# Two transformer layers: experts, rotary attention with distance bias, decay recurrence, output

A Trainium2 kernel in raw Bass, and a series of changes to it. Each change is traced through the code, then its result is given.

The kernel runs as consecutive blocks (`prepare`, `experts`, `project`, `attend`, `recur`, `finish`), each with one instruction stream per engine, ordered by counted semaphores. In `attend`, 32 iterations (8 head pairs by 4 batches) each handle 16 tiles of 128 query rows, 8 for each of two heads, held in slots 0 and 1. A tile passes from PE (`scores`) to the vector engine (`bias_max`), the scalar engine (`exp`), GPSIMD (`low`) and `sp` (`lo_turn`); `turn`, `by_v`, `out` and `scale_share` finish it. The leads `LS`, `LE` and `LT` say how many tiles ahead of step `u` each stage works. Between its transposes `sp` also loads the next iteration's `QS`, `KS` and `KL`, the value rows, and, once per head pair, four parts of each bias table `TB[s]`, counted on `qk_in`, `v_in` and `tab_in`.

## The inputs

The reference program's inputs, by name, type and shape:

~~~text
L0_attn_x: float32 [4, 1024, 128]
L0_attn_qkv_w: float32 [3072, 128]
L0_attn_out_w: float32 [128, 1024]
L0_attn_bias_p: float32 [16, 1, 1]
L0_attn_bias_a: float32 [16, 1, 1]
L0_attn_rope_freqs: float32 [32]
L0_ffn_attn_nw: float32 [128]
L0_ffn_attn_nb: float32 [128]
L0_ffn_wg: float32 [128, 8]
L0_ffn_inter_w: float32 [8, 128, 512]
L0_ffn_inter_b: float32 [8, 512]
L0_ffn_output_w: float32 [8, 512, 128]
L0_ffn_output_b: float32 [8, 128]
L0_ffn_res_inter_w: float32 [128, 512]
L0_ffn_res_inter_b: float32 [512]
L0_ffn_res_output_w: float32 [512, 128]
L0_ffn_res_output_b: float32 [128]
L0_ffn_res_coef: float32 [128, 2]
L1_attn_q_w: float32 [128, 128]
L1_attn_k_w: float32 [128, 128]
L1_attn_v_w: float32 [128, 128]
L1_attn_o_w: float32 [128, 128]
L1_attn_cs_w1: float32 [32, 128]
L1_attn_cs_b1: float32 [32]
L1_attn_cs_w2: float32 [16, 32]
L1_attn_cs_b2: float32 [16]
L1_attn_decay_params: float32 [16, 8]
L1_ffn_gate_W: float32 [8, 128]
L1_ffn_gate_b: float32 [8]
L1_ffn_wi_W: float32 [512, 128]
L1_ffn_wi_b: float32 [512]
L1_ffn_wo_W: float32 [128, 512]
L1_ffn_wo_b: float32 [128]
L1_ffn_lora_A: float32 [8, 4, 128]
L1_ffn_lora_B: float32 [8, 512, 4]
~~~

## The kernel

This version passes the check below. Parts that the changes do not touch are left out, as marked.

~~~python
from contextlib import ExitStack
import math
import concourse.bass as bass
from concourse import mybir
ALU = mybir.AluOpType
ACT = mybir.ActivationFunctionType
AX_X = mybir.AxisListType.X
F32 = mybir.dt.float32
BF16 = mybir.dt.bfloat16
I32 = mybir.dt.int32
U32 = mybir.dt.uint32
P = 128
B, S, D = 4, 1024, 128
NT = B * S // P
BT = S // P
H, DH = 16, 64
G = H // 2
E, F, R = 8, 512, 4
FT = F // P
CAP = B * S // E
SCALE = 1.0 / math.sqrt(DH)
ER = E * R
NZ = E + ER
NV = BT
RING = 4
DMA = 16
CH = 512
MAGIC = 12582912.0
# ... lines 29 to 31 left out
TAB = 2 * S - P
FLEN = 2 * S
# ... lines 34 to 66 left out
def prepare(nc, K, io, sb, ps, sem):
# ... lines 68 to 87 left out
    ZQ = E * CAP * D // P // 4
    Z = sb("zeros", [P, ZQ])
# ... lines 90 to 100 left out
    CT = CH // P
    NR = NT // CT
    X, XN, A, AT = K.XN, K.XN, K.SACC, sb("a_t", [P, B * S])
# ... lines 104 to 107 left out
    NW = NT - NV
# ... lines 109 to 118 left out
    COUNT_JOB = 2
    W_JOBS = 6
# ... lines 121 to 124 left out
    def take_out(act, j):
        act.wait_ge(o_ready, j + 1)
        act.copy(K.G0[:, j * CT:j * CT + CT, :], op[j % 2][:]).then_inc(o_out, 1)
# ... lines 128 to 130 left out
    with nc.Block() as block:
# ... lines 132 to 159 left out
        def _(g):
# ... lines 161 to 195 left out
            for t in range(NT):
                g.indirect_dma_start(out=K.disp, out_offset=bass.IndirectOffsetOnAxis(scatter_idx[:, t:t + 1], 0),
                                     in_=A[:, t, :], in_offset=None, bounds_check=E * CAP - 1,
                                     oob_is_err=False).then_inc(scat, DMA)
        @block.vector
        def _(v):
# ... lines 202 to 364 left out
        def _(act):
# ... lines 366 to 383 left out
            for n, (kind, b) in enumerate(turns):
                dst = K.XNT if kind == "xn" else AT
                act.wait_ge(tr_ready, n + 1)
                rows = dst[:, b * S:b * S + S]
                act.copy(rows if kind == "a" else rows[:, ::-1], tp[n % 2][:]).then_inc(tr_out, 1)
                for t in v_tiles(n):
                    v_high(t)
# ... lines 391 to 448 left out
def experts(nc, K, io, sb, ps, sem):
# ... lines 450 to 458 left out
    COS, SIN = K.COS, K.SIN
# ... lines 460 to 471 left out
    CT = CAP // P
    TABLE_JOB = E - 3
    w1, w2, dx = K.w1, K.w2, K.dx
    with nc.Block() as block:
        @block.sync
        def _(sp):
            sp.dma_start(b1[:], io["inter_b"]).then_inc(bias_in, DMA)
            sp.dma_start(b2[:], io["output_b"].rearrange("e d -> (e d)").partition_broadcast(P)).then_inc(bias_in, DMA)
            sp.dma_start(b2r[:], io["res_output_b"].partition_broadcast(P)).then_inc(bias_in, DMA)
            for i in range(P // (DH // 2)):
                sp.dma_start(freq[32 * i:32 * i + 32, :], io["freqs"].rearrange("(p o) -> p o", o=1)).then_inc(fr_in, DMA)
            for r in range(2):
                sp.dma_start(K.wqk[r][:], io["wqk"][r]).then_inc(K.wqk_in[r], DMA)
            sp.dma_start(bp[:], io["bias_p"]).then_inc(bp_in, DMA)
            sp.dma_start(ba[:], io["bias_a"]).then_inc(bp_in, DMA)
            for e in range(E):
                sp.wait_ge(o_out, e + 1)
                sp.dma_start(K.eout[bass.ts(e, CAP), :].rearrange("(c p) d -> p c d", p=P), eo[e % 2][:]).then_inc(e_wr[e % 2], DMA)
                if e + RING < E:
                    load_expert(sp, K, io, e + RING)
                    load_rows(sp, K, e + RING)
                if e == TABLE_JOB + 1:
                    sp.wait_ge(f_ready, 1)
                    sp.dma_start(K.fscr, dist[:]).then_inc(f_wr, DMA)
            sp.wait_ge(f_wr, DMA)
        @block.gpsimd
        def _(g):
            g.iota(pos[:], pattern=[[1, S]], base=0, channel_multiplier=0,
                   allow_small_or_imprecise_dtypes=True).then_inc(pos_made, 1)
            g.iota(dist[:], pattern=[[1, FLEN]], base=-(S - 1), channel_multiplier=0,
                   allow_small_or_imprecise_dtypes=True).then_inc(pos_made, 1)
            g.memset(half_pi[:], math.pi / 2).then_inc(pos_made, 1)
            g.memset(one_col[:], 1.0).then_inc(pos_made, 1)
            g.memset(sign[:], 1.0).then_inc(pos_made, 1)
            for h in range(2):
                g.wait_ge(pos_made, 5 + h)
                g.memset(sign[h * DH:h * DH + DH // 2, :], -1.0).then_inc(pos_made, 1)
        @block.tensor
        def _(pe):
            def turn(e):
                pe.wait_ge(K.d_in[e % RING], DMA * (e // RING + 1))
                if e >= 2:
                    pe.wait_ge(dt_out, e - 1)
                for c in range(CT):
                    mm = pe.transpose(tp[e % 2][:, c * P:c * P + P], dx[e % RING][:, c, :], K.ident[:])
                mm.then_inc(dt_ready, 1)
# ... lines 518 to 545 left out
        def _(act):
            act.wait_ge(bias_in, 3 * DMA)
            for e in range(E):
                for i in range(FT):
                    act.wait_ge(h_ready, FT * e + i + 1)
                    if e >= 2 and i == 0:
                        act.wait_ge(o_ready, e - 1)
                    act.activation(hT[e % 2][:, i, :], hp[i][:], ACT.Gelu_apprx_tanh, bias=b1[:, e, i:i + 1]).then_inc(h_out, 1)
                if e == TABLE_JOB:
                    act.wait_ge(sin_arg, 1)
                    for k in range(2):
                        step = 1 - 2 * k
                        act.activation(SIN[:, k, :], ang[:, ::step], ACT.Sin, scale=sign[:, 0:1]).then_inc(sin_out, 1)
                        act.activation(COS[:, k, :], tn[:, ::step], ACT.Sin, bias=half_pi[:, 0:1], scale=-1.0).then_inc(sin_out, 1)
                    act.wait_ge(ln_arg, 1)
                    act.activation(dist[:], dist[:], ACT.Ln, bias=one_col[0:H, 0:1], scale=ba[:, 0:1]).then_inc(ln_out, 1)
        @block.vector
        def _(v):
# ... lines 564 to 601 left out
            for e in range(E):
# ... lines 603 to 605 left out
                if e < B:
                    residual(e)
                elif e == B:
                    angles()
                    distances()
# ... lines 611 to 616 left out
def project(nc, K, io, sb, ps, sem):
    qk_ready, pair, turned = sem("qk_ready"), sem("pair"), sem("rope_turned")
    hi_ready, lo_ready, qk_wr = sem("hi_ready"), sem("lo_ready"), [sem(f"qk_wr{s}") for s in range(4)]
    gath, mixed, mix_ready, g0_ready = sem("gathered"), sem("moe_scaled"), sem("mix_ready"), sem("g0_ready")
    COS, SIN = K.COS, K.SIN
# ... lines 622 to 626 left out
    NC = S // CH
    XNT = K.XNT
# ... lines 629 to 632 left out
    NJ = B * NC
    LEAD = 2
# ... lines 635 to 642 left out
    def rope(v, gi, j):
        c, s, r = j % NC, j % 2, j % 4
        cs = slice(c * CH, c * CH + CH)
        q4 = pp[s][:].rearrange("p (k w) c -> p k w c", w=2)
        v.wait_ge(qk_ready, gi * NJ + (j + 1))
        v.tensor_tensor(q4[:, :, 1, :], q4[:, :, 1, :], SIN[:, :, cs], ALU.mult).then_inc(turned, 1)
        v.tensor_tensor(t1[s][:], q4[:, :, 0, :], COS[:, :, cs], ALU.mult).then_inc(turned, 1)
        v.wait_ge(lo_ready, gi * NJ + max(j, 1))
        v.wait_ge(turned, gi * (2 * NJ) + 2 * (j + 1))
        v.tensor_tensor(rq[r][:], q4[:, :, 1, :], t1[s][:], ALU.add).then_inc(pair, 1)
    def hi_part(act, gi, j):
        s = j % 4
        act.wait_ge(pair, gi * NJ + (j + 3))
        act.wait_ge(qk_wr[s], gi * (DMA * NJ // 4) + (DMA * (j // 4) + 1))
        act.copy(parts[s][:, 0::2, :], rq[s][:]).then_inc(hi_ready, 1)
# ... lines 658 to 666 left out
    with nc.Block() as block:
        @block.sync
        def _(sp):
            with sp.Fori(0, G // 2 - 1) as gh:
                for r in range(2):
                    sp.wait_ge(qk_ready, gh * (2 * NJ) + (r + 1) * NJ)
                    sp.dma_start(wqk[r][:], io["wqk"][bass.ds(gh * 2 + (r + 2), 1)].rearrange("o p k m -> (o p) k m")).then_inc(wqk_in[r], DMA)
            for s in range(4):
                sp.wait_ge(qk_wr[s], DMA * NJ // 4 + 1)
            for s in range(2):
                load_scores_in(sp, K, 0, s)
                for k in range(4):
                    load_table(sp, K, 0, s, k)
        @block.gpsimd
        def _(g):
            def gather(t):
                g.indirect_dma_start(out=K.MOE[:, t, :], out_offset=None, in_=K.eout,
                                     in_offset=bass.IndirectOffsetOnAxis(K.gather_idx[:, t:t + 1], 0),
                                     bounds_check=E * CAP - 1, oob_is_err=False).then_inc(gath, DMA)
            def mix(b):
                n = slice(b * BT, b * BT + BT)
                g.tensor_tensor(K.MOE[:, n, :], K.MOE[:, n, :], last_axis(K.coef_moe[:, n], D), ALU.mult).then_inc(mixed, 1)
            def mix_in(b):
                n = slice(b * BT, b * BT + BT)
                g.wait_ge(mixed, b + 1)
                g.tensor_tensor(K.G0[:, n, :], K.G0[:, n, :], K.MOE[:, n, :], ALU.add).then_inc(mix_ready, 1)
            for gi in range(G):
                for j, b, c in jobs():
                    lo_part(g, gi, j)
                    n = gi * NJ + j
                    if n == 0:
                        for s in range(2):
                            g.wait_ge(K.e_wr[s], DMA * E // 2)
                    if n < 3 * NT // 2:
                        if n % 3 < 2:
                            gather(n // 3 * 2 + n % 3)
                    elif n % 2 == 0:
                        k = (n - 3 * NT // 2) // 2
                        if k == 0:
                            g.wait_ge(gath, DMA * NT)
                        (mix, mix_in)[k % 2](k // 2)
        @block.vector
        def _(v):
            for _ in range(2):
                v.nop().then_inc(pair, 1)
            v.nop().then_inc(lo_ready, LEAD + 1)
            with v.Fori(0, G) as gi:
                for j, b, c in jobs():
                    rope(v, gi, j)
        @block.scalar
        def _(act):
            for s in range(4):
                act.nop().then_inc(qk_wr[s], 1)
            def step(gi, u, there):
                if there(u + LEAD):
                    hi_part(act, gi, u + LEAD)
                if there(u):
                    write(act, gi, u)
            run_jobs(act, step)
            act.wait_ge(mix_ready, B)
            act.activation(K.G0[:], K.G0[:], ACT.Silu).then_inc(g0_ready, 1)
            for s in range(4):
                act.wait_ge(qk_wr[s], G * (DMA * NJ // 4) + 1)
        @block.tensor
        def _(pe):
            with pe.Fori(0, G // 2) as gh:
                for r in range(2):
                    pe.wait_ge(wqk_in[r], gh * DMA + DMA)
                    for j, b, c in jobs():
                        s = j % 2
                        pe.wait_ge(pair, gh * (2 * NJ) + (r * NJ + j + 1))
                        x, lo = XNT[:, b * S:b * S + S], c * CH
                        for i in range(4):
                            rows = x[:, S - lo - CH:S - lo][:, ::-1] if i < 2 else x[:, lo:lo + CH]
                            mm = pe.matmul(pp[s][:, i, :], wqk[r][:, i, :], rows, start=True, stop=True)
                        mm.then_inc(qk_ready, 1)
def load_scores_in(sp, K, ix, s):
    q = K.qkscr[bass.ds(ix % B * G + ix // B, 1)].rearrange("o p k c -> (o p) k c")
    rows = slice(s * DH, s * DH + DH)
    sp.dma_start(K.QS[s][0:DH, :], q[rows, 0, :]).then_inc(K.qk_in[s], DMA)
    sp.dma_start(K.QS[s][DH:P, :], q[rows, 1, :]).then_inc(K.qk_in[s], DMA)
    sp.dma_start(K.KS[s][0:DH, :], q[rows, 2, :]).then_inc(K.qk_in[s], DMA)
    sp.dma_start(K.KS[s][DH:P, :], q[rows, 2, :]).then_inc(K.qk_in[s], DMA)
    sp.dma_start(K.QX[s][DH:P, :], q[rows, 0, :]).then_inc(K.qk_in[s], DMA)
    for c in range(2):
        cols = slice(c * CH, c * CH + CH)
        sp.dma_start(K.KL[s][c * DH:c * DH + DH, cols], q[rows, 3, cols]).then_inc(K.qk_in[s], DMA)
def load_table(sp, K, g, s, k):
    n = TAB // 4
    tab = bass.AP(tensor=K.fscr.tensor, offset=(g * 2 + s) * FLEN + k * n, ap=[[1, P], [1, n]])
    sp.dma_start(K.TB[s][:, k * n:k * n + n], tab).then_inc(K.tab_in[s], DMA)
def attend(nc, K, io, sb, ps, sem):
    qk_in, tab_in = K.qk_in, K.tab_in
    v_in, wo_in = [sem(f"av_in{s}") for s in range(2)], sem("aw_in")
    s_ready, biased, exped = sem("s_ready"), sem("biased"), sem("exped")
    turned, hi_act, hi_dve = sem("turned"), sem("hi_by_act"), sem("hi_by_dve")
    low_made, lo_in = sem("low_made"), [sem(f"lo_in{i}") for i in range(4)]
    pv_ready, ot_ready, op_ready, zeroed = sem("pv_ready"), [sem(f"ot_ready{c}") for c in range(2)], sem("op_ready"), sem("acc_zeroed")
    scaled, added, add_begun = sem("scaled"), sem("added"), sem("add_begun")
    recip = sem("recip")
    QS, QX, KS, KL, TB = K.QS, K.QX, K.KS, K.KL, K.TB
    VV = [sb(f"v_hi_lo{s}", [P, BT, 2 * DH], BF16) for s in range(2)]
    WO = sb("wo_rows", [P, H, P])
    SB = [sb(f"scores{i}", [P, S]) for i in range(2)]
    NP, NL = 4, 4
    PR = [sb(f"probs{i}", [P, S]) for i in range(NP)]
    LQ = [sb(f"probs_lo{i}", [P, S], BF16) for i in range(NL)]
    ident16 = sb("ident_bf16", [P, P], BF16)
    PT = sb("probs_t_hi", [P, 2 * BT, BT, P], BF16)
    LO = sb("probs_t_lo", [P, 2 * BT, BT, P], BF16)
    WB = sb("wo_parts", [P, 2, H, P], BF16)
    OH = [sb(f"out_t_hi{i}", [P, CH], BF16) for i in range(2)]
    OL = [sb(f"out_t_lo{i}", [P, CH], BF16) for i in range(2)]
    SH = sb("share", [P, 4, D])
    ot_hi, wo_ready = [sem(f"ot_hi{c}") for c in range(2)], sem("wo_ready")
    neg_max, row_sum = sb("neg_max", [P, 16]), sb("row_sum", [P, 16])
    inv = sb("inv_sum", [P, 16])
    gate = sb("wait_holder", [P, 2])
    sp_ = [ps(f"score_ps{i}", [P, S]) for i in range(2)]
    tp = [ps(f"turn_ps{i}", [P, BT, P], BF16) for i in range(2)]
    ov = [ps(f"pv_ps{i}", [P, 4, P]) for i in range(2)]
    PRB = [PR[i][:].bitcast(BF16)[:, 1::2] for i in range(NP)]
    def by_dve(n):
        return n % 2 == 1
    def copied(eng, it, n):
        if by_dve(n):
            eng.wait_ge(hi_dve, at(it, BT, (n + 1) // 2))
        else:
            eng.wait_ge(hi_act, at(it, BT, n // 2 + 1))
    NI = B * G
    U = 2 * BT
    LV = 2
    LS, LE, LT = LV + 12, LV + 11, LV + 9
    HI_STEPS, V_STEPS, OUT_STEP, PROJ_STEP = 4, 6, 6, 7
    def run(eng, step):
        for u in range(-LS, 0):
            step(0, u, lambda x: 0 <= x < U)
        with eng.Fori(0, NI - 1) as it:
            for u in range(U):
                step(it, u, lambda x: True)
        for u in range(U):
            step(NI - 1, u, lambda x: x < U)
    def at(it, n, add):
        return it * n + add
    with nc.Block() as block:
        LOADS = (BT - 2, U - 2)
        @block.sync
        def _(sp):
            def load_v(ix, s):
                row = H * 2 * DH
                v = bass.AP(tensor=K.vscr.tensor, offset=(ix % B) * (BT * P * row) + ((ix // B) * 2 + s) * (2 * DH),
                            ap=[[row, P], [P * row, BT], [1, 2 * DH]])
                sp.dma_start(VV[s][:], v).then_inc(v_in[s], DMA)
            def lo_turn(it, n):
                r = n % U
                sp.wait_ge(low_made, at(it, U, n + 1))
                if n % BT == 0 and not (isinstance(it, int) and it == 0):
                    sp.wait_ge(pv_ready, at(it, 2, n // BT - 1))
                sp.sem_inc(add_begun, 1)
                sp.dma_start(LO[:, r, :, :], LQ[n % NL][:], transpose=True).then_inc(lo_in[n % NL], DMA)
            def units(g, b, last=False):
                it = g * B + b
                for n in range(U):
                    lo_turn(it, n)
                    s = n // BT
                    if n % BT == 2 and not (isinstance(it, int) and it == 0):
                        sp.wait_ge(op_ready, at(it, 4, 2 * (s + 1) - 4))
                        load_v(it, s)
                    if n in LOADS and not (last and b == B - 1):
                        s = LOADS.index(n)
                        sp.wait_ge(s_ready, at(it, U, BT * (s + 1)))
                        sp.wait_ge(biased, at(it, U, BT * (s + 1)))
                        load_scores_in(sp, K, it + 1, s)
                    if LOADS[0] < n <= LOADS[0] + 4 and b == B - 1 and not last:
                        load_table(sp, K, g + 1, 0, n - LOADS[0] - 1)
                    k = (n - LOADS[1] - 1) % U
                    if k < 4 and n > LOADS[1] and b == B - 1 and not last:
                        load_table(sp, K, g + 1, 1, k)
                    elif k < 4 and n < BT and b == 0 and not (isinstance(it, int) and it == 0):
                        load_table(sp, K, g, 1, k)
            for s in range(2):
                load_v(0, s)
            sp.dma_start(WO[:], io["wo2"].rearrange("h p m -> p h m")).then_inc(wo_in, DMA)
            for b in range(B):
                units(0, b)
            with sp.Fori(1, G - 1) as g:
                for b in range(B):
                    units(g, b)
            for b in range(B):
                units(G - 1, b, last=True)
        @block.tensor
        def _(pe):
            halves = [slice(c * CH, c * CH + CH) for c in range(2)]
            def scores(it, n):
                s, k = n // BT % 2, n // U
                if n % BT == 0:
                    pe.wait_ge(qk_in[s], at(it, 7 * DMA, 7 * DMA * (k + 1)))
                if not (isinstance(it, int) and it == 0 and n < 2):
                    pe.wait_ge(biased, at(it, U, n - 1))
                q = slice(n % BT * P, n % BT * P + P)
                for cs in halves:
                    pe.matmul(sp_[n % 2][:, cs], QS[s][:, q], KS[s][:, cs], start=True, stop=False)
            def low_keys(n):
                s = n // BT % 2
                for i in range(2):
                    q = slice((n + i) % BT * P, (n + i) % BT * P + P)
                    for c, cs in enumerate(halves):
                        rows = slice(c * DH, c * DH + DH)
                        mm = pe.matmul(sp_[i][:, cs], (QS, QX)[c][s][rows, q], KL[s][rows, cs], start=False, stop=True)
                    mm.then_inc(s_ready, 1)
            def turn(it, n):
                pe.wait_ge(exped, at(it, U, n + 1))
                if not (isinstance(it, int) and it == 0 and n < 2):
                    copied(pe, it, n - 2)
                for k in range(BT):
                    mm = pe.transpose(tp[n % 2][:, k, :], PRB[n % NP][:, k * P:k * P + P], ident16[:])
                mm.then_inc(turned, 1)
            def by_v(it, hh, j):
                h = hh % 2
                if j == 0:
                    pe.wait_ge(v_in[h], at(it, DMA, DMA * (hh // 2 + 1)))
                    copied(pe, it, BT * hh + BT - 2)
                    copied(pe, it, BT * hh + BT - 1)
                if j == HI_STEPS:
                    for i in range(NL):
                        pe.wait_ge(lo_in[i], at(it, DMA * U // NL, DMA * BT // NL * (hh + 1)))
# ... lines 893 to 895 left out
                for k in range(j % 2 * 4, j % 2 * 4 + 4):
                    if j < HI_STEPS:
                        r = BT * h + 4 * i
                        mm = pe.matmul(ov[i][:], VV[h][:, k, :], PT[:, r:r + 4, k, :], start=(k == 0),
                                       stop=False, skip_group_check=True)
                    else:
                        for c in range(2):
                            r = BT * h + 4 * c
                            mm = pe.matmul(ov[c][c * DH:c * DH + DH], VV[h][:, k, 0:DH], LO[:, r:r + 4, k, :],
                                           start=False, stop=(k == BT - 1), skip_group_check=True)
                if j == V_STEPS - 1:
                    mm.then_inc(pv_ready, 1)
            def out(it, hh):
                w = it // B * 2 + hh % 2
                pe.wait_ge(wo_ready, 2)
                w_hi, w_lo = [WB[:, i, bass.ds(w, 1), :].rearrange("p o m -> p (o m)") for i in range(2)]
                for c in range(2):
                    pe.wait_ge(ot_ready[c], at(it, 2, hh + 1))
                    for k in range(4):
                        q = slice(k * P, k * P + P)
                        pe.matmul(ov[c][:, k, :], OH[c][:, q], w_hi, start=(k == 0), stop=False, skip_group_check=True)
                        pe.matmul(ov[c][:, k, :], OH[c][:, q], w_lo, start=False, stop=False, skip_group_check=True)
                        mm = pe.matmul(ov[c][:, k, :], OL[c][:, q], w_hi, start=False, stop=True, skip_group_check=True)
                    mm.then_inc(op_ready, 1)
            def step(it, u, there):
                n = u + LV
                pair = there(u + LS) and (u + LS) % 2 == 0
                if pair:
                    scores(it, u + LS)
                if there(u + LT):
                    turn(it, u + LT)
                if pair:
                    scores(it, u + LS + 1)
                    low_keys(u + LS)
                if there(n) and n % BT == PROJ_STEP:
                    out(it, n // BT)
                if there(n) and n % BT < V_STEPS:
                    by_v(it, n // BT, n % BT)
            pe.wait_ge(zeroed, 2)
            run(pe, step)
        @block.vector
        def _(v):
            def bias_max(it, n):
                s, t = n // BT % 2, n % BT
                v.wait_ge(s_ready, at(it, U, n + 1))
                if t == 0:
                    v.wait_ge(tab_in[s], (it + n // U) // B * (4 * DMA) + 4 * DMA)
                if not (isinstance(it, int) and it == 0 and n < 2):
                    v.wait_ge(exped, at(it, U, n - 1))
                j = t * P
                v.memset(gate[:, n % 2:n % 2 + 1], 0.0)
                v.tensor_tensor_reduce(SB[n % 2][:], sp_[n % 2][:], TB[s][:, j:j + S], -1.0, 3.0e38,
                                       ALU.add, ALU.min, neg_max[:, n % 16:n % 16 + 1]).then_inc(biased, 1)
            def invert(it, hh):
                h = hh % 2
                v.wait_ge(exped, at(it, U, BT * (hh + 1)))
                v.wait_ge(scaled, at(it, 4, 2 * hh + 2))
                v.reciprocal(inv[:, BT * h:BT * h + BT], row_sum[:, BT * h:BT * h + BT]).then_inc(recip, 1)
# ... lines 954 to 958 left out
            def untile(it, n):
                if n % BT == 1 and not (isinstance(it, int) and it == 0 and n < U):
                    v.wait_ge(pv_ready, at(it, 2, n // BT - 1))
                v.wait_ge(turned, at(it, U, n + 1))
                v.tensor_copy(PT[:, n % U, :, :], tp[n % 2][:]).then_inc(hi_dve, 1)
            def take_out(it, hh):
                v.wait_ge(pv_ready, at(it, 2, hh + 1))
                v.tensor_copy(OH[1][:], ov[1][:].rearrange("p t q -> p (t q)")).then_inc(ot_hi[1], 1)
                for c in range(2):
                    v.wait_ge(ot_hi[c], at(it, 2, hh + 1))
                    v.tensor_tensor(OL[c][:], ov[c][:].rearrange("p t q -> p (t q)"), OH[c][:],
                                    ALU.subtract).then_inc(ot_ready[c], 1)
            def scale_share(it, hh):
                h = hh % 2
                v.wait_ge(recip, at(it, 2, hh + 1))
                v.wait_ge(op_ready, at(it, 4, 2 * hh + 1))
                v.wait_ge(added, at(it, 2, hh + 1))
                v.tensor_tensor(SH[:], ov[0][:], last_axis(inv[:, BT * h:BT * h + 4], D), ALU.mult).then_inc(scaled, 1)
                v.wait_ge(op_ready, at(it, 4, 2 * hh + 2))
                v.wait_ge(scaled, at(it, 4, 2 * hh + 2))
                for k in range(4):
                    row = (it % B) * BT + 4 + k
                    acc = K.SACC[:, row, :] if isinstance(row, int) else K.SACC[:, bass.ds(row, 1), :].rearrange("p o d -> p (o d)")
                    ins = v.scalar_tensor_tensor(out=acc, in0=ov[1][:, k, :], scalar=inv[:, BT * h + 4 + k:BT * h + 5 + k],
                                                 in1=acc, op0=ALU.mult, op1=ALU.add)
                ins.then_inc(scaled, 1)
            def step(it, u, there):
                n = u + LV
                hh, j = n // BT, n % BT
                if isinstance(it, int) and it == 0 and u == 4 - LS:
                    split_wo()
                if there(n) and j == OUT_STEP:
                    take_out(it, hh)
                if there(u + LS):
                    bias_max(it, u + LS)
                if there(n) and j == HI_STEPS:
                    invert(it, hh)
                if there(n) and j == PROJ_STEP:
                    scale_share(it, hh)
                if there(u + LT) and by_dve(u + LT):
                    untile(it, u + LT)
            v.memset(K.SACC[:], 0.0).then_inc(zeroed, 1)
            v.tensor_copy(ident16[:], K.ident[:]).then_inc(zeroed, 1)
            v.nop().then_inc(scaled, 2)
            run(v, step)
        @block.scalar
        def _(act):
            def exp(it, n):
                act.wait_ge(biased, at(it, U, n + 1))
                if not (isinstance(it, int) and it == 0 and n < NP):
                    act.wait_ge(turned, at(it, U, n - NP + 1))
                    act.wait_ge(low_made, at(it, U, n - NP + 1))
                m = n % 16
                if n % BT == 0 and not (isinstance(it, int) and it == 0 and n < U):
                    act.wait_ge(recip, at(it, 2, n // BT - 1))
                act.activation(PR[n % NP][:], SB[n % 2][:], ACT.Exp, bias=neg_max[:, m:m + 1], scale=-1.0,
                               accum_out=row_sum[:, m:m + 1]).then_inc(exped, 1)
            def untile(it, n):
                if n % BT == 0 and not (isinstance(it, int) and it == 0 and n < U):
                    act.wait_ge(pv_ready, at(it, 2, n // BT - 1))
                act.wait_ge(turned, at(it, U, n + 1))
                act.copy(PT[:, n % U, :, :], tp[n % 2][:]).then_inc(hi_act, 1)
            def take_out(it, hh):
                act.wait_ge(pv_ready, at(it, 2, hh + 1))
                act.copy(OH[0][:], ov[0][:].rearrange("p t q -> p (t q)")).then_inc(ot_hi[0], 1)
            def step(it, u, there):
                n = u + LV
                if there(n) and n % BT == OUT_STEP:
                    take_out(it, n // BT)
                if there(u + LE):
                    exp(it, u + LE)
                if there(u + LT) and not by_dve(u + LT):
                    untile(it, u + LT)
            run(act, step)
        @block.gpsimd
        def _(g):
            def low(it, n):
                g.wait_ge(exped, at(it, U, n + 1))
                if not (isinstance(it, int) and it == 0 and n < NL):
                    g.wait_ge(lo_in[n % NL], at(it, DMA * U // NL, DMA * (n // NL)))
                g.tensor_tensor(LQ[n % NL][:], PR[n % NP][:], PRB[n % NP], ALU.subtract).then_inc(low_made, 1)
            def add_share(it, h):
                g.wait_ge(scaled, at(it, 4, 2 * h + 3))
                g.sem_inc(add_begun, 1)
                row = (it % B) * BT
                acc = K.SACC[:, row:row + 4, :] if isinstance(row, int) else K.SACC[:, bass.ds(row, 4), :]
                g.tensor_tensor(acc, acc, SH[:], ALU.add).then_inc(added, 1)
            def step(it, u, there):
                if there(u + LT):
                    low(it, u + LT)
                if there(u) and u % BT == BT - 2:
                    add_share(it, u // BT)
            g.wait_ge(zeroed, 1)
            g.nop().then_inc(added, 1)
            run(g, step)
def recur(nc, K, io, sb, ps, sem):
# ... lines 1055 to 1068 left out
    ZL = sb("z_rows", [P, NT, NZ])
# ... lines 1070 to 1077 left out
    QT, KT = sb("q_t", [P, 2, S]), sb("k_t", [P, 2, S])
    C1, LAM = sb("cs_hidden", [D // 4, S]), sb("lam", [P, 2, S])
    SC, WT = sb("state", [P, 2, S]), sb("q_state", [P, 2, S])
# ... lines 1081 to 1083 left out
    FE = 8
    N = B * FE
    X, XN, X1, XNT = K.X, K.XN, K.X, K.XNT
    JOBS = [("turn", 0), ("turn", 1), ("c1", 0), ("c1", 1), ("k", 0), ("k", 1), ("c2", 0), ("c2", 1),
            ("q", 0), ("q", 1), ("z", 0)]
    NA = len(JOBS)
    FIRST = 8
    AT = [(0, 2), (2, 4), (4, 5), (5, 6), (6, 7), (7, 8), (8, 10), (10, 11)]
# ... lines 1092 to 1096 left out
    with nc.Block() as block:
        @block.sync
        def _(sp):
            def load_x(b):
                sp.dma_start(X[:, b * BT:b * BT + BT, :],
                             io["x"][b].rearrange("(t p) d -> p t d", p=P)).then_inc(x_in[min(b, 1)], DMA)
            load_x(0)
            for dst, src in ((wq[:], io["q_w"]), (wk[:], io["k_w"]), (c1w[:], io["cs_w1"]),
                             (c2w[:], io["cs_w2"]), (c1b[:], io["cs_b1"]), (c2b[:], io["cs_b2"])):
                sp.dma_start(dst, src).then_inc(w_in, DMA)
            sp.dma_start(base[:], io["decay"]).then_inc(w_in, DMA)
            for b in range(1, B):
                load_x(b)
            sp.dma_start(wv[:], io["v_w"]).then_inc(vo_in, DMA)
            sp.dma_start(wo[:], io["o_w"]).then_inc(vo_in, DMA)
            sp.dma_start(wz[:], io["wz"]).then_inc(wz_in, DMA)
            sp.dma_start(gb[:], io["gate_b"].partition_broadcast(P)).then_inc(wz_in, DMA)
            for dst, src in ((lbf[0:ER, :], io["lora_b"]), (lbf[ER:2 * ER, :], io["lora_b"]), (lbf[2 * ER:3 * ER, :], io["lora_b"]),
                             (K.wi[:], io["wi"]),
                             (K.wo1[:], io["wo_t"].rearrange("(i p) d -> p i d", p=P)),
                             (K.wib[:], io["wi_b"]), (K.wob[:], io["wo_b"].partition_broadcast(P))):
                sp.dma_start(dst, src).then_inc(K.fin_in, DMA)
            sp.wait_ge(K.fin_in, 7 * DMA)
        @block.vector
        def _(v):
# ... lines 1122 to 1166 left out
            v.wait_ge(x_in[0], DMA)
            first = slice(0, BT)
            ch.link(v.tensor_tensor(prod[0][:], K.SACC[:, first, :], K.G0[:, first, :], ALU.mult))
            ch.link(v.tensor_tensor(X1[:, first, :], X[:, first, :], prod[0][:], ALU.add))
# ... lines 1171 to 1270 left out
        def _(pe):
            def made_rows(n):
# ... lines 1273 to 1275 left out
                for c in range(2):
                    half = slice(c * CH, c * CH + CH)
                    mm = pe.matmul(pj[n % 2][:, half], wv[:, f, :], XNT[:, b * S + c * CH:b * S + c * CH + CH],
                                   start=True, stop=True)
                mm.then_inc(made, 1)
            def aux(b, i):
# ... lines 1282 to 1287 left out
                if kind == "turn":
                    if c == 0:
                        pe.wait_ge(xn_ready, b + 1)
                    for k in range(4):
                        mm = pe.transpose(dst[:, k * P:k * P + P], XN[:, b * BT + 4 * c + k, :], K.ident[:])
                elif kind == "c1":
                    pe.wait_ge(aux_out, job_end(b, "turn", c))
                    mm = pe.matmul(dst[0:D // 4, :], c1w[:], x, start=True, stop=True)
                elif kind == "c2":
                    pe.wait_ge(aux_out, job_end(b, "c1", c))
                    mm = pe.matmul(dst[:], c2w[:], C1[:, c * CH:c * CH + CH], start=True, stop=True)
                elif kind == "z":
                    for t in range(BT):
                        mm = pe.matmul(dst[:, t * NZ:t * NZ + NZ], XNT[:, (b * BT + t) * P:(b * BT + t + 1) * P], wz[:],
# ... lines 1302 to 1331 left out
def finish(nc, K, io, sb, ps, sem):
# ... lines 1333 to 1336 left out
    ZT = sb("z_t_parts", [3 * ER, B * S], BF16)
    z_up = sem("z_up")
    hT = [sb(f"fhid{i}", [P, FT, CH]) for i in range(2)]
    Y = [sb(f"y{i}", [P, 4, D]) for i in range(2)]
    pb = [ps(f"fin_ps{i}", [P, CH]) for i in range(8)]
    NJ = NT // 4
    with nc.Block() as block:
        @block.sync
        def _(sp):
            for j in range(NJ):
                sp.wait_ge(x2_ready, j + 1)
                b, t = j // 2, 4 * (j % 2)
                sp.dma_start(io["out"][b].rearrange("(t p) d -> p t d", p=P)[:, t:t + 4, :],
                             K.X[:, 4 * j:4 * j + 4, :]).then_inc(out_wr, DMA)
            sp.wait_ge(out_wr, DMA * NJ)
        @block.gpsimd
        def _(g):
            for j in range(NJ):
                g.wait_ge(mixed, j + 1)
                n = slice(4 * j, 4 * j + 4)
                g.tensor_tensor(K.X[:, n, :], K.X[:, n, :], K.S1[:, n, :], ALU.add).then_inc(x2_ready, 1)
        @block.tensor
        def _(pe):
# ... lines 1360 to 1364 left out
            def hidden(j):
                for i in range(FT):
                    if j >= 1:
                        pe.wait_ge(h_out, FT * (j - 1) + i + 1)
                    pe.matmul(pb[i][:], wi[:, i * P:i * P + P], K.XNT[:, j * CH:j * CH + CH], start=True, stop=False)
                    pe.matmul(pb[i][:], lb[:, i * P:i * P + P], ZT[:, j * CH:j * CH + CH],
                              start=False, stop=True).then_inc(h_ready, 1)
            def out(j):
                s = j % 2
# ... lines 1374 to 1388 left out
        def _(act):
            for j in range(NJ):
                act.wait_ge(zt_ready, j + 1)
                act.copy(ZT[:, j * CH:j * CH + CH], pb[j][0:3 * ER, :]).then_inc(z_up, 1)
            def relu(j):
                for i in range(FT):
                    act.wait_ge(h_ready, FT * j + i + 1)
                    if j >= 2 and i == 0:
                        act.wait_ge(o_ready, j - 1)
                    act.activation(hT[j % 2][:, i, :], pb[i][:], ACT.Relu, bias=wib[:, i:i + 1]).then_inc(h_out, 1)
            def gate(j):
                act.wait_ge(y_ready, j + 1)
                act.activation(Y[j % 2][:], Y[j % 2][:], ACT.Silu).then_inc(g1_ready, 1)
            for j in range(NJ):
                relu(j)
                if j >= 1:
                    gate(j - 1)
            gate(NJ - 1)
        @block.vector
        def _(v):
            low = slice(2 * ER, 3 * ER)
            for j in range(NJ):
                v.wait_ge(z_up, j + 1)
                v.tensor_tensor(ZT[low, j * CH:j * CH + CH], pb[j][low, :], ZT[low, j * CH:j * CH + CH],
                                ALU.subtract).then_inc(zt_out, 1)
            for j in range(NJ):
                s, n = j % 2, slice(4 * j, 4 * j + 4)
                v.wait_ge(o_ready, j + 1)
                if j >= 2:
                    v.wait_ge(mixed, j - 1)
                v.tensor_tensor(Y[s][:], pb[4 + s][:].rearrange("p (t d) -> p t d", d=D), mid_axis(wob[:], 4),
                                ALU.add).then_inc(y_ready, 1)
                v.wait_ge(g1_ready, j + 1)
                v.tensor_tensor(K.S1[:, n, :], K.S1[:, n, :], Y[s][:], ALU.mult).then_inc(mixed, 1)
def program(nc, io):
    with ExitStack() as outer:
        def maker(stack):
            def sb(name, shape, dt=F32):
                return stack.enter_context(nc.sbuf_tensor(name, shape, dt))
            def ps(name, shape, dt=F32):
                return stack.enter_context(nc.psum_tensor(name, shape, dt))
            return sb, ps
        def sem(name):
            return outer.enter_context(nc.semaphore(name))
        sb, _ = maker(outer)
        K = Shared()
        K.ident = sb("ident", [P, P])
        K.G0, K.SACC = sb("g0", [P, NT, D]), sb("s0", [P, NT, D])
        K.disp = nc.dram_tensor("dispatch", [E * CAP, D], F32, kind="Internal").ap()
        K.eout = nc.dram_tensor("expert_rows", [E * CAP, D], F32, kind="Internal").ap()
        K.fscr = nc.dram_tensor("bias_by_distance", [H, FLEN], F32, kind="Internal").ap()
        K.vscr = nc.dram_tensor("v_parts", [NT, P, H, 2 * DH], BF16, kind="Internal").ap()
        K.qkscr = nc.dram_tensor("qk_parts", [B * G, P, 4, S], BF16, kind="Internal").ap()
        def run(block):
            with ExitStack() as own:
                block_sb, block_ps = maker(own)
                block(nc, K, io, block_sb, block_ps, sem)
        K.qk_in, K.tab_in = [[sem(f"{n}_in{s}") for s in range(2)] for n in ("aqk", "at")]
        with ExitStack() as heads:
            sb_in, _ = maker(heads)
            K.QS = [sb_in(f"q_hi_lo{s}", [P, S], BF16) for s in range(2)]
            K.QX = [sb_in(f"q_hi_again{s}", [P, S], BF16) for s in range(2)]
            K.KS = [sb_in(f"k_hi_hi{s}", [P, S], BF16) for s in range(2)]
            K.KL = [sb_in(f"k_lo_lo{s}", [P, S], BF16) for s in range(2)]
            K.TB = [sb_in(f"bias_tab{s}", [P, TAB]) for s in range(2)]
            with ExitStack() as layer0:
                sb0, _ = maker(layer0)
                K.XNT = sb0("xn_t", [P, B * S])
                K.wv, K.wv_in = sb0("wv", [P, H * DH]), sem("wv_in")
                K.eo, K.e_wr = [sb0(f"expert_out{i}", [P, CAP // P, D]) for i in range(2)], [sem("e_wr0"), sem("e_wr1")]
                K.wqk, K.wqk_in = [sb0(f"wqk{i}", [P, 4, P]) for i in range(2)], [sem(f"wqk_in{i}") for i in range(2)]
                K.COS, K.SIN = sb0("cos_tables", [P, 2, S]), sb0("sin_tables", [P, 2, S])
                K.coef_moe, K.gather_idx = sb0("coef_moe", [P, NT]), sb0("gather_idx", [P, NT], U32)
                with ExitStack() as moe:
                    sb_moe, _ = maker(moe)
                    K.XN, K.coef_res = sb_moe("xn", [P, NT, D]), sb_moe("coef_res", [P, NT])
                    K.w1 = [sb_moe(f"w1_{i}", [P, F]) for i in range(RING)]
# ... lines 1466 to 1480 left out
def layouts(inp):
    import numpy as np
    a = {k: np.ascontiguousarray(v) for k, v in inp.items()}
    c = np.ascontiguousarray
    qkv = a["L0_attn_qkv_w"].reshape(3, H, DH, D)
    def pair(w):
        return w.reshape(G, P, D).transpose(0, 2, 1)
    def swapped(w):
        return np.concatenate([w[:, DH // 2:], w[:, :DH // 2]], axis=1)
    wqk = np.stack([pair(qkv[0]), pair(swapped(qkv[0])), pair(qkv[1]), pair(swapped(qkv[1]))], axis=2)
    wo = a["L0_attn_out_w"].reshape(D, H, DH).transpose(1, 2, 0)
    wo2 = np.concatenate([wo, wo], axis=1)
    he = a["L1_attn_v_w"].reshape(H, 8, D)
# ... lines 1494 to 1497 left out
    return dict(
        x=a["L0_attn_x"], wqk=c(wqk), wv=c(a["L0_attn_qkv_w"][2 * H * DH:].T), wo2=c(wo2),
        bias_p=a["L0_attn_bias_p"].reshape(H, 1), bias_a=a["L0_attn_bias_a"].reshape(H, 1), freqs=a["L0_attn_rope_freqs"],
        attn_nw=a["L0_ffn_attn_nw"], attn_nb=a["L0_ffn_attn_nb"], wg=a["L0_ffn_wg"], inter_w=a["L0_ffn_inter_w"],
# ... lines 1502 to 1511 left out
def kernel(**inputs):
    import numpy as np
    import concourse.bacc as bacc
    from concourse.bass_utils import run_bass_kernel_spmd
    nc = bacc.Bacc("TRN2", target_bir_lowering=False, num_devices=1)
    arrays, aps = {}, {}
    for name, a in layouts(inputs).items():
        arrays[f"in_{name}"] = a
        aps[name] = nc.dram_tensor(f"in_{name}", a.shape, mybir.dt.from_np(a.dtype), kind="ExternalInput").ap()
    aps["out"] = nc.dram_tensor("out_0", [B, S, D], F32, kind="ExternalOutput").ap()
# ... lines 1522 to 1525 left out
~~~

## The check

Each version is built for the chip and then run in the instruction-level simulator with its race detector on. The run must end, and the outputs must be finite and agree with the reference within bounds. A version can fail by a data race (a PSUM bank conflict among them), a semaphore race, a deadlock, NaN or inf, wrong values, a read of memory that it has not written, or a refusal by the build. The simulator fills memory that was never written with NaN and refuses most reads of bytes that still belong to an earlier tile.

## Change 1, to the kernel above

~~~diff
--- before.py
+++ after.py
@@ -747,10 +747,8 @@
     sp.dma_start(K.QS[s][DH:P, :], q[rows, 1, :]).then_inc(K.qk_in[s], DMA)
     sp.dma_start(K.KS[s][0:DH, :], q[rows, 2, :]).then_inc(K.qk_in[s], DMA)
     sp.dma_start(K.KS[s][DH:P, :], q[rows, 2, :]).then_inc(K.qk_in[s], DMA)
-    sp.dma_start(K.QX[s][DH:P, :], q[rows, 0, :]).then_inc(K.qk_in[s], DMA)
-    for c in range(2):
-        cols = slice(c * CH, c * CH + CH)
-        sp.dma_start(K.KL[s][c * DH:c * DH + DH, cols], q[rows, 3, cols]).then_inc(K.qk_in[s], DMA)
+    sp.dma_start(K.KL[s][0:DH, :], q[rows, 3, :]).then_inc(K.qk_in[s], DMA)
+    sp.dma_start(K.KL[s][DH:P, :], q[rows, 3, :]).then_inc(K.qk_in[s], DMA)
 def load_table(sp, K, g, s, k):
     n = TAB // 4
     tab = bass.AP(tensor=K.fscr.tensor, offset=(g * 2 + s) * FLEN + k * n, ap=[[1, P], [1, n]])
@@ -764,7 +762,7 @@
     pv_ready, ot_ready, op_ready, zeroed = sem("pv_ready"), [sem(f"ot_ready{c}") for c in range(2)], sem("op_ready"), sem("acc_zeroed")
     scaled, added, add_begun = sem("scaled"), sem("added"), sem("add_begun")
     recip = sem("recip")
-    QS, QX, KS, KL, TB = K.QS, K.QX, K.KS, K.KL, K.TB
+    QS, KS, KL, TB = K.QS, K.KS, K.KL, K.TB
     VV = [sb(f"v_hi_lo{s}", [P, BT, 2 * DH], BF16) for s in range(2)]
     WO = sb("wo_rows", [P, H, P])
     SB = [sb(f"scores{i}", [P, S]) for i in range(2)]
@@ -796,7 +794,7 @@
     NI = B * G
     U = 2 * BT
     LV = 2
-    LS, LE, LT = LV + 12, LV + 11, LV + 9
+    LS, LE, LT = LV + 11, LV + 10, LV + 9
     HI_STEPS, V_STEPS, OUT_STEP, PROJ_STEP = 4, 6, 6, 7
     def run(eng, step):
         for u in range(-LS, 0):
@@ -809,7 +807,7 @@
     def at(it, n, add):
         return it * n + add
     with nc.Block() as block:
-        LOADS = (BT - 2, U - 2)
+        LOADS = (BT, U - 1)
         @block.sync
         def _(sp):
             def load_v(ix, s):
@@ -839,10 +837,8 @@
                         load_scores_in(sp, K, it + 1, s)
                     if LOADS[0] < n <= LOADS[0] + 4 and b == B - 1 and not last:
                         load_table(sp, K, g + 1, 0, n - LOADS[0] - 1)
-                    k = (n - LOADS[1] - 1) % U
-                    if k < 4 and n > LOADS[1] and b == B - 1 and not last:
-                        load_table(sp, K, g + 1, 1, k)
-                    elif k < 4 and n < BT and b == 0 and not (isinstance(it, int) and it == 0):
+                    k = n + U - LOADS[1] - 1
+                    if k < 4 and b == 0 and not (isinstance(it, int) and it == 0):
                         load_table(sp, K, g, 1, k)
             for s in range(2):
                 load_v(0, s)
@@ -856,24 +852,18 @@
                 units(G - 1, b, last=True)
         @block.tensor
         def _(pe):
-            halves = [slice(c * CH, c * CH + CH) for c in range(2)]
             def scores(it, n):
-                s, k = n // BT % 2, n // U
-                if n % BT == 0:
-                    pe.wait_ge(qk_in[s], at(it, 7 * DMA, 7 * DMA * (k + 1)))
+                s, t, k = n // BT % 2, n % BT, n // U
+                if t == 0:
+                    pe.wait_ge(qk_in[s], at(it, 6 * DMA, 6 * DMA * (k + 1)))
                 if not (isinstance(it, int) and it == 0 and n < 2):
                     pe.wait_ge(biased, at(it, U, n - 1))
-                q = slice(n % BT * P, n % BT * P + P)
-                for cs in halves:
-                    pe.matmul(sp_[n % 2][:, cs], QS[s][:, q], KS[s][:, cs], start=True, stop=False)
-            def low_keys(n):
-                s = n // BT % 2
-                for i in range(2):
-                    q = slice((n + i) % BT * P, (n + i) % BT * P + P)
-                    for c, cs in enumerate(halves):
-                        rows = slice(c * DH, c * DH + DH)
-                        mm = pe.matmul(sp_[i][:, cs], (QS, QX)[c][s][rows, q], KL[s][rows, cs], start=False, stop=True)
-                    mm.then_inc(s_ready, 1)
+                o, q = sp_[n % 2], slice(t * P, t * P + P)
+                cs = [slice(c * CH, c * CH + CH) for c in range(2)]
+                for c in range(2):
+                    pe.matmul(o[:, cs[c]], QS[s][:, q], KS[s][:, cs[c]], start=True, stop=False)
+                    mm = pe.matmul(o[:, cs[c]], QS[s][:, q], KL[s][:, cs[c]], start=False, stop=True)
+                mm.then_inc(s_ready, 1)
             def turn(it, n):
                 pe.wait_ge(exped, at(it, U, n + 1))
                 if not (isinstance(it, int) and it == 0 and n < 2):
@@ -919,14 +909,10 @@
                     mm.then_inc(op_ready, 1)
             def step(it, u, there):
                 n = u + LV
-                pair = there(u + LS) and (u + LS) % 2 == 0
-                if pair:
+                if there(u + LS):
                     scores(it, u + LS)
                 if there(u + LT):
                     turn(it, u + LT)
-                if pair:
-                    scores(it, u + LS + 1)
-                    low_keys(u + LS)
                 if there(n) and n % BT == PROJ_STEP:
                     out(it, n // BT)
                 if there(n) and n % BT < V_STEPS:
~~~

The low-key product becomes full-height matmuls over a `KL` loaded into both row halves, `QX` goes unused, scores are issued one tile per step, and leads and load points move. Two things are to be checked: whether `qk_in` counts match the DMAs of `load_scores_in`, and whether `sp` can reach each new `LOADS` point without waiting on work that itself waits for that load.

`load_scores_in` issues two DMAs into each of `QS[s]`, `KS[s]` and `KL[s]`: six, each adding 16 to `qk_in[s]`. `project` loads each slot once and `units` once in every iteration but the last, and `scores` waits for `at(it, 6 * DMA, 6 * DMA * (k + 1))`. So 96 is added and 96 awaited per load. Both row halves of `KL` are filled, so the full-height matmul reads written rows, and every tile raises `s_ready` once.

With `LS` = 13, PE needs the next slot 0 for tile 16 at `u` = 3 and slot 1 for tile 24 at `u` = 11. At `n` = 8 `sp` needs `low_made` for tile 8, scored at `u` = -5, and `pv_ready` 2·`it`, raised at `u` = 11 of the iteration before. At `n` = 15 it needs tile 15, scored at `u` = 2; its `op_ready` wait at `n` = 10 is met by `out` at `u` = 13 of the iteration before.

All that PE work precedes the step that needs the load. Table parts 0 to 3 go out at `n` = 9 to 12 for slot 0 and `n` = 0 to 3 for slot 1.

Verdict: it passes the check.

Result: the version passed the check.

## Change 2, on top of change 1

~~~diff
--- before.py
+++ after.py
@@ -807,7 +807,7 @@
     def at(it, n, add):
         return it * n + add
     with nc.Block() as block:
-        LOADS = (BT, U - 1)
+        LOADS = (BT - 2, U - 2)
         @block.sync
         def _(sp):
             def load_v(ix, s):
@@ -977,7 +977,7 @@
                     take_out(it, hh)
                 if there(u + LS):
                     bias_max(it, u + LS)
-                if there(n) and j == HI_STEPS:
+                if there(n) and j == V_STEPS - 1:
                     invert(it, hh)
                 if there(n) and j == PROJ_STEP:
                     scale_share(it, hh)
@@ -1433,7 +1433,6 @@
         with ExitStack() as heads:
             sb_in, _ = maker(heads)
             K.QS = [sb_in(f"q_hi_lo{s}", [P, S], BF16) for s in range(2)]
-            K.QX = [sb_in(f"q_hi_again{s}", [P, S], BF16) for s in range(2)]
             K.KS = [sb_in(f"k_hi_hi{s}", [P, S], BF16) for s in range(2)]
             K.KL = [sb_in(f"k_lo_lo{s}", [P, S], BF16) for s in range(2)]
             K.TB = [sb_in(f"bias_tab{s}", [P, TAB]) for s in range(2)]
~~~

The change moves `LOADS` to `(BT - 2, U - 2)`, runs `invert` one step later, and drops the `QX` allocation. Two things are to be checked: whether `load_table` still issues all four parts of `TB[1]` that `bias_max` counts on `tab_in[1]`, and whether `invert` still raises `recip` before any work it depends on must wait for the `exp` that reuses `row_sum`.

`k = n + U - LOADS[1] - 1` is `n` + 16 - 14 - 1 = `n` + 1. Under `k < 4` only `n` = 0, 1, 2 load, giving parts 1, 2 and 3. Part 0 of `TB[1]` is never issued after `project`, so a head pair adds 48 to `tab_in[1]`. `project` added 64, so at `it` = 4 the count stops at 112, while `bias_max` asks for 1·64 + 64 = 128.

`invert` now stands at `u` = 3. Before it the vector engine passes `bias_max` for tile 16, which needs `exped` only through tile 14. The `exp` of tile 16 sits at `u` = 4 and waits for this `recip`, so that order holds. `attend` no longer unpacks `QX`.

At `it` = 4 the vector engine therefore stops at tile 8 with `biased` at 72. `exp` waits for `biased` 73, `low` for `exped` 73, and `sp` in `lo_turn` at `n` = 8 for `low_made` 73. The next slot-1 `load_table` stands behind that wait, at `it` = 8. The circle is closed.

Verdict: it deadlocks.

Result: the version deadlocked.

~~~text
DeadlockException: Deadlock detected!
simulate(): machine quiescent with 13 timeline(s) still parked — deadlock:
  Core 0: DVE waits for SP, SP waits for PL, PL waits for ACT, ACT waits for DVE.
  The program has branches, so an instruction said to be still to come may never run.
  Core 0: DVE is stuck at I-5119 (EventSemaphore, just before kernel.py:932): at_in1 (Sem103) is 112 and must be >= 128. SP I-3052 (DMACopy, kernel.py:755) adds 16 on each pass of its loop, and SP is stuck in that loop at I-3146; 5 more instructions would add to it.
  Core 0: SP is stuck at I-3146 (EventSemaphore, just before kernel.py:824): low_made (Sem201) is 72 and must be >= 73. PL I-5503 (TensorTensor, kernel.py:1025) adds 1 on each pass of its loop, and PL is stuck in that loop at I-5591; 20 more instructions would add to it.
[cut]
~~~

## Change 3, on top of change 1

~~~diff
--- before.py
+++ after.py
@@ -837,8 +837,10 @@
                         load_scores_in(sp, K, it + 1, s)
                     if LOADS[0] < n <= LOADS[0] + 4 and b == B - 1 and not last:
                         load_table(sp, K, g + 1, 0, n - LOADS[0] - 1)
-                    k = n + U - LOADS[1] - 1
-                    if k < 4 and b == 0 and not (isinstance(it, int) and it == 0):
+                    k = (n - LOADS[1] - 1) % U
+                    if k < 4 and n > LOADS[1] and b == B - 1 and not last:
+                        load_table(sp, K, g + 1, 1, k)
+                    elif k < 4 and n < BT and b == 0 and not (isinstance(it, int) and it == 0):
                         load_table(sp, K, g, 1, k)
             for s in range(2):
                 load_v(0, s)
@@ -977,7 +979,7 @@
                     take_out(it, hh)
                 if there(u + LS):
                     bias_max(it, u + LS)
-                if there(n) and j == HI_STEPS:
+                if there(n) and j == V_STEPS - 1:
                     invert(it, hh)
                 if there(n) and j == PROJ_STEP:
                     scale_share(it, hh)
@@ -1433,7 +1435,6 @@
         with ExitStack() as heads:
             sb_in, _ = maker(heads)
             K.QS = [sb_in(f"q_hi_lo{s}", [P, S], BF16) for s in range(2)]
-            K.QX = [sb_in(f"q_hi_again{s}", [P, S], BF16) for s in range(2)]
             K.KS = [sb_in(f"k_hi_hi{s}", [P, S], BF16) for s in range(2)]
             K.KL = [sb_in(f"k_lo_lo{s}", [P, S], BF16) for s in range(2)]
             K.TB = [sb_in(f"bias_tab{s}", [P, TAB]) for s in range(2)]
~~~

The change rewrites the condition that places the `load_table` calls for slot 1, runs `invert` one step later, and drops the `QX` allocation. Two things are to be checked: whether each head pair still gets all four parts of `TB[1]` exactly once with `LOADS` at `(BT, U - 1)`, and whether the later `recip` leaves no circular wait among `exp`, `bias_max` and `invert`.

With `LOADS[1]` = 15, `k = (n - LOADS[1] - 1) % U` equals `n`. The branch with `n > LOADS[1]` needs `n` above 15 and never runs. The other runs at `b == 0` for `n` = 0 to 3, issuing parts 0 to 3 once: 64 per pair, as `bias_max` awaits. Before them `sp` waited at `n` = 15 for `biased` 16·(`it` + 1) of the previous iteration, so the old table's readers are done. Reaching `n` = 3 takes `low_made` for tile 3, ahead of tile 8, the new table's first reader.

`invert` now runs at `u` = 3 and `u` = 11; the `exp` calls that wait for its `recip`, tiles 16 and 24, stand at `u` = 4 and `u` = 12. Just before `invert`, `bias_max` takes tile 16 or 24, needing `exped` only through tile 14 or 22; its `tab_in` wait needs `low` no further than tile 12, or tile 3 of the next iteration. `invert` itself needs `exped` for its own eight tiles and `scaled` from the preceding head. None of that is behind the held `exp`. `scale_share` follows two steps later, and `attend` no longer unpacks `QX`.

Verdict: it passes the check.

Result: the version passed the check.

## Change 4, to the kernel above

~~~diff
--- before.py
+++ after.py
@@ -809,7 +809,7 @@
     def at(it, n, add):
         return it * n + add
     with nc.Block() as block:
-        LOADS = (BT - 2, U - 2)
+        LOADS = (BT, U - 1)
         @block.sync
         def _(sp):
             def load_v(ix, s):
~~~

The change moves the points at which `sp` loads the next scores operands from `(BT - 2, U - 2)` to `(BT, U - 1)`. Two things are to be checked: whether `sp` reaches each load without needing work queued behind the `qk_in` wait in `scores`, and whether the slot-1 `load_table` branches still issue all four parts of `TB[1]` once per head pair.

With `LS` = 14, PE meets the `qk_in[0]` wait for tile 16 at `u` = 2 and the `qk_in[1]` wait for tile 24 at `u` = 10. At `n` = 8 `sp` needs `low_made` for tile 8. That tile was scored at `u` = -6; its `exp` needs `turned` for tile 4, done at `u` = -7, and its `low` needs `lo_in` for tile 4, which `sp` already issued. The `pv_ready` wait for 2·`it` is met at `u` = 11 of the iteration before.

At `n` = 15 `sp` needs tile 15, scored at `u` = 0, with `turned` for tile 11, also at `u` = 0. Its `op_ready` wait at `n` = 10 is met at `u` = 13 of the iteration before. Both loads therefore go out without the steps they release.

For the tables, `k = (n - LOADS[1] - 1) % U` is now `n`. The branch `n > LOADS[1]` never holds, and the `elif` issues parts 0 to 3 at `n` = 0 to 3 with `b == 0`. That adds 64 to `tab_in[1]` per head pair, the amount `bias_max` awaits, after `sp` saw `biased` for the old table's last tile. Reaching `n` = 3 takes `low_made` for tile 3, ahead of tile 8, the new table's first reader; slot 0's parts at `n` = 9 to 12 take it through tile 12, ahead of tile 16.

Verdict: it passes the check.

Result: the version passed the check.

## Change 5, to the kernel above

~~~diff
--- before.py
+++ after.py
@@ -839,10 +839,8 @@
                         load_scores_in(sp, K, it + 1, s)
                     if LOADS[0] < n <= LOADS[0] + 4 and b == B - 1 and not last:
                         load_table(sp, K, g + 1, 0, n - LOADS[0] - 1)
-                    k = (n - LOADS[1] - 1) % U
-                    if k < 4 and n > LOADS[1] and b == B - 1 and not last:
-                        load_table(sp, K, g + 1, 1, k)
-                    elif k < 4 and n < BT and b == 0 and not (isinstance(it, int) and it == 0):
+                    k = n + U - LOADS[1] - 1
+                    if k < 4 and b == 0 and not (isinstance(it, int) and it == 0):
                         load_table(sp, K, g, 1, k)
             for s in range(2):
                 load_v(0, s)
~~~

The change replaces the two-branch placement of slot-1 `load_table` calls with a single branch at the start of a head pair's first batch, leaving `LOADS` as it was. Two things are to be checked: whether `k` takes every value from 0 to 3 so that `tab_in[1]` reaches the count `bias_max` awaits, and whether every part of `TB[1]` is overwritten only after its last reader.

`LOADS[1]` stays 14, so `k = n + U - LOADS[1] - 1` is `n` + 1, and `k < 4` admits `n` = 0, 1, 2. Parts 1, 2 and 3 of `TB[1]` are issued and part 0 is not. `project` put 64 on `tab_in[1]` for the first head pair; the second adds 3·16 = 48, total 112. For its first slot-1 tile `bias_max` waits for `(it + n // U) // B * (4 * DMA) + 4 * DMA` = 128.

The three parts that are issued follow, in `sp`'s stream, the wait at `n` = 14 of the previous iteration for `biased` 16·(`it` + 1). Every tile that read the old `TB[1]` has finished by then, so the overwriting is ordered.

The missing part closes a circle at `it` = 4. The vector engine stops at tile 8 with `biased` = 4·16 + 8 = 72. `exp` needs `biased` 73, `low` needs `exped` 73, and `lo_turn` at `n` = 8 needs `low_made` 73. `sp` would next issue a part of `TB[1]` at `it` = 8, behind that wait, so `tab_in[1]` never reaches 128.

Verdict: it deadlocks.

Result: the version deadlocked.

~~~text
DeadlockException: Deadlock detected!
simulate(): machine quiescent with 9 timeline(s) still parked — deadlock:
  Core 0: DVE waits for SP, SP waits for PL, PL waits for ACT, ACT waits for DVE.
  The program has branches, so an instruction said to be still to come may never run.
  Core 0: DVE is stuck at I-5175 (EventSemaphore, just before kernel.py:944): at_in1 (Sem103) is 112 and must be >= 128. SP I-3062 (DMACopy, kernel.py:757) adds 16 on each pass of its loop, and SP is stuck in that loop at I-3161; 5 more instructions would add to it.
  Core 0: SP is stuck at I-3161 (EventSemaphore, just before kernel.py:826): low_made (Sem201) is 72 and must be >= 73. PL I-5563 (TensorTensor, kernel.py:1037) adds 1 on each pass of its loop, and PL is stuck in that loop at I-5651; 20 more instructions would add to it.
[cut]
~~~

## Change 6, on top of change 1

~~~diff
--- before.py
+++ after.py
@@ -909,7 +909,8 @@
                     mm.then_inc(op_ready, 1)
             def step(it, u, there):
                 n = u + LV
-                if there(u + LS):
+                pair = there(u + LS) and (u + LS) % 2 == 0
+                if pair:
                     scores(it, u + LS)
                 if there(u + LT):
                     turn(it, u + LT)
@@ -977,7 +978,7 @@
                     take_out(it, hh)
                 if there(u + LS):
                     bias_max(it, u + LS)
-                if there(n) and j == HI_STEPS:
+                if there(n) and j == V_STEPS - 1:
                     invert(it, hh)
                 if there(n) and j == PROJ_STEP:
                     scale_share(it, hh)
@@ -1433,7 +1434,6 @@
         with ExitStack() as heads:
             sb_in, _ = maker(heads)
             K.QS = [sb_in(f"q_hi_lo{s}", [P, S], BF16) for s in range(2)]
-            K.QX = [sb_in(f"q_hi_again{s}", [P, S], BF16) for s in range(2)]
             K.KS = [sb_in(f"k_hi_hi{s}", [P, S], BF16) for s in range(2)]
             K.KL = [sb_in(f"k_lo_lo{s}", [P, S], BF16) for s in range(2)]
             K.TB = [sb_in(f"bias_tab{s}", [P, TAB]) for s in range(2)]
~~~

The change puts the `scores` call under a test for an even tile index, runs `invert` one step later, and drops the `QX` allocation. Two things are to be checked: whether every tile that `bias_max` awaits on `s_ready` has its `scores` issued, and whether `invert` still raises `recip` before any work it depends on must wait for the `exp` that reuses `row_sum`.

`scores` writes `sp_[n % 2]` and raises `s_ready` once per call. Under `pair` it is called for even tiles only, so each call writes `sp_[0]`. `bias_max(0, 0)` passes at `s_ready` 1 and raises `biased` to 1. That releases `scores` for tile 2, whose wait is `biased` 1, and `s_ready` becomes 2. `bias_max(0, 1)` waits for 2, so tile 2's increment admits it to `sp_[1]`, where tile 1 was never scored.

`invert` moves to `u` = 3, ahead of the `exp` of tile 16 at `u` = 4, and needs `exped` only for its own eight tiles; that order holds. `attend` unpacks no `QX`.

The `tensor_tensor_reduce` of tile 1 thus reads `score_ps1`, which this block has not written, and the check refuses such a read; a chip would use leftover PSUM contents as scores. A second fault lies one tile on: `bias_max(0, 2)` needs `s_ready` 3, which comes from `scores` for tile 4, which waits for `biased` 3 from `bias_max(0, 2)`. The vector engine takes tile 1 first, so the unwritten read is met first.

Verdict: it reads memory that it has not written, or goes out of bounds.

Result: the version read memory that it had not written, or went out of bounds.

~~~text
RuntimeError: Attempt to read data for psum tensor score_ps1 (id: 18) accessed memory that's potentially conflicting with
  - proj_ps0 (line 1416, 
~~~
